# A change to a kernel

A Trainium2 kernel in raw Bass. Each change is traced through the code before it is run; then its result is given, and at the end why.

## The inputs

The reference program's inputs, by name, type and shape:

~~~text
x: float32 [16, 128, 256]
ctx_2048: float32 [16, 128, 256]
L0_attn_wq: float32 [256, 256]
L0_attn_wk: float32 [256, 256]
L0_attn_wv: float32 [256, 256]
L0_attn_wo: float32 [256, 256]
L0_attn_bern_u: float32 [1, 16]
L0_ffn_router_w: float32 [32, 256]
L0_ffn_e_bias: float32 [32]
L0_ffn_W_gate: float32 [32, 256, 128]
L0_ffn_W_up: float32 [32, 256, 128]
L0_ffn_W_down: float32 [32, 128, 256]
L0_ffn_shared_gate: float32 [256, 256]
L0_ffn_shared_up: float32 [256, 256]
L0_ffn_shared_down: float32 [256, 256]
L1_attn_W_key: float32 [64, 256]
L1_attn_W_value: float32 [64, 256]
L1_attn_W_output: float32 [256, 64]
L1_attn_W_shift: float32 [256, 256]
L1_attn_gate: float32 [256]
L1_attn_time_decay: float32 [64]
L1_attn_time_first: float32 [64]
L1_attn_ln_gamma: float32 [256]
L1_attn_ln_beta: float32 [256]
L1_ffn_router_w: float32 [256, 8]
L1_ffn_gate_up_w: float32 [8, 256, 256]
L1_ffn_down_w: float32 [8, 128, 256]
L1_ffn_shared_gate_w: float32 [256, 128]
L1_ffn_shared_up_w: float32 [256, 128]
L1_ffn_shared_down_w: float32 [128, 256]
~~~

## The kernel

This version passes the check below. Parts that the changes do not touch are left out, as marked.

~~~python
from contextlib import ExitStack
import concourse.bass as bass
from concourse import mybir
F32 = mybir.dt.float32
I32 = mybir.dt.int32
U32 = mybir.dt.uint32
ALU = mybir.AluOpType
ACT = mybir.ActivationFunctionType
AX = mybir.AxisListType
NB, T, D = 16, 128, 256
KT = D // 128
EPS = 1e-5
# ... lines 13 to 74 left out
def await_count(eng, sem, count):
    if isinstance(count, int) and count <= 0:
        return
    eng.wait_ge(sem, count)
# ... lines 79 to 87 left out
    def did(self, ins):
        ins.then_inc(self.sem, 1)
        self.n += 1
    def sync(self, eng, but=0):
        await_count(eng, self.sem, self.base + self.n - but)
def buffer_uses(n, past=0):
    return lambda k, m: (n - k + past) // m + 1
def pipeline(eng, step, head, unroll, last_phase, count=None, per_step=0, total=NB,
             past=0, per_turn=None, begun=0, between=None):
# ... lines 97 to 114 left out
        count.base, count.n = base + turns * n0, 0
# ... lines 116 to 119 left out
def decoder_kernel(nc, A, out):
    with ExitStack() as ctx:
# ... lines 122 to 144 left out
        dve_chain, act_chain = Count(sem("dve_done")), Count(sem("act_done"))
# ... lines 146 to 229 left out
        scope.close()
        ctx.callback(scope.close)
        h_all = sb("h_all", [128, NB, D])
        m_hc = sb("m_hc", [128, 2, D])
        RING = 8
        wgu = sb("wgu", [128, EXS, KT, 2 * I0])
        wdn = sb("wdn", [128, EXS, D])
        m_wr = sb("m_wr", [128, KT, EX0])
        m_wgu = sb("m_wgu", [128, KT, 2 * SH0])
        m_wdn = sb("m_wdn", [128, KT, D])
        m_hT = sb("m_hT", [128, 2, KT, T])
        m_sig = sb("m_sig", [128, 2, SH0])
        m_hid = sb("m_hid", [128, 2, SH0])
        m_hidT = sb("m_hidT", [128, KT, T])
        m_bias = sb("m_bias", [128, EX0])
        RG = 4
        l_hT = h_all[:, :, :].rearrange("p (t b) c -> p t (b c)", t=KT).rearrange("p t (b c) -> p t b c", b=NB)
        r_score = sb("r_score", [128, 2, RG, EX0])
        r_own = sb("r_own", [128, RG, EX0])
        r_sc = sb("r_sc", [128, RG, EX0])
        r_hot = sb("r_hot", [128, RG, TOP0, EX0])
        r_t = sb("r_t", [128, RG, TOP0, EX0])
        r_g = [sb(f"r_g{i}", [128, RG, GROUPS]) for i in range(2)]
        r_pair = [sb(f"r_pair{i}", [128, RG, GROUPS, 2]) for i in range(2)]
# ... lines 254 to 260 stand in the diff
        r_chosen = sb("r_chosen", [128, RG, EX0])
        r_seen = sb("r_seen", [128, EX0])
        r_all = sb("r_all", [128, EX0])
        r_w = sb("r_w", [128, RG, TOP0])
        r_sum = sb("r_sum", [128, RG])
        r_k = [sb(f"r_k{i}", [128, RG, TOP0]) for i in range(3)]
        GB = 4
        both = sb("both", [128, NB * ROW + GB * TOP0 * D])
        rows = both[:, 0:NB * ROW].rearrange("p (b d) -> p b d", b=NB)
        g_y = both[:, NB * ROW:].rearrange("p (b k d) -> p b k d", b=GB, k=TOP0)
        m_slot = sb("m_slot", [128, NB, TOP0], U32)
        r_taken, m_logit_in_psum = (sem(x) for x in ("r_taken", "m_logit_in_psum"))
        XBUF = 4
        LOADS0, SENT0 = EX0 // 2 // XBUF, EX0 // 4
        GU = (1, 4)
        d_x = sb("d_x", [128, XBUF, ROW])
        d_xT = sb("d_xT", [128, 2, KT, CAP])
        d_sig = sb("d_sig", [CAP, I0])
        d_hid = sb("d_hid", [CAP, 2, I0])
        d_hidT = sb("d_hidT", [128, 2, CAP])
        YBUF = 8
        e_x = c_e[:, 1].rearrange("p a b c -> p (a b c)")[:, 0:2 * XBUF * ROW].rearrange("p (q a d) -> p q a d", q=XBUF, a=2)
        e_y = c_e[0:CAP, 0].rearrange("p a b c -> p (a b c)")[:, 0:YBUF * D].rearrange("p (a b) -> p a b", a=YBUF)
        d_own = sb("d_own", [CAP, 2, TOP0])
# ... lines 285 to 294 left out
        (m_h_ready, m_hT_in_psum, m_hT_ready, m_gu_in_psum, m_sig_ready, m_hid_ready, m_hidT_in_psum,
         m_hidT_ready, m_out_in_psum, m_s_ready, m_hot_ready, m_rank_in_psum, m_slot_ready, rows_sent) = (
            sem(x) for x in (
                "m_h_ready", "m_hT_in_psum", "m_hT_ready", "m_gu_in_psum", "m_sig_ready", "m_hid_ready",
                "m_hidT_in_psum", "m_hidT_ready", "m_out_in_psum", "m_s_ready", "m_hot_ready",
# ... lines 300 to 376 left out
        def stats(dve, count, b, ready=None, way=0):
# ... lines 378 to 381 left out
        def stats_part(dve, count, b, part, ready=None, way=0):
# ... lines 383 to 385 left out
            elif part == 1:
# ... lines 387 to 391 left out
        def pool_rstd(pool, b, done, stats_of=None, ready=None):
            await_count(pool, stats_of or stats_ready, done + b + 1)
# ... lines 394 to 478 left out
        def attn_scalar(act):
            nc.scalar.preload_act_table_set("natural_log_exp_and_others")
            count = act_chain
            def step(n, u, uses):
                p0, p1 = u % 2, (u - 1) % 2
                if live(n, 4):
                    await_count(act, a_o_in_psum, n - 5)
                    for q in range(4):
                        act.wait_ge(a_pT_in_psum, 4 * (n - 4) + q + 1)
                        nc.scalar.copy(a_pT[:, p0, 4 * q:4 * q + 4, :].rearrange("p h c -> p (h c)"),
                                       bank[0:NK0, 4 + q, :]).then_inc(a_pT_ready, 1)
                if live(n, 2):
                    act.wait_ge(a_qkT_in_psum, n - 1)
                    await_count(act, a_s_in_psum, n - 3)
                    nc.scalar.copy(a_qT[:, p0].rearrange("p t c -> p (t c)"),
                                   bank[:, 3, 0:KT * T]).then_inc(a_qT_ready, 1)
                if live(n, 0):
# ... lines 496 to 498 left out
                    nc.scalar.copy(a_hT[:, p0], src).then_inc(a_hT_ready, 1)
                    nc.scalar.copy(a_hTk[:, p0, :, 0:SINK], src[:, :, 0:SINK]).then_inc(a_hT_ready, 1)
                    nc.scalar.copy(a_hTk[:, p0, :, SINK:NK0], src[:, :, REC0:T]).then_inc(a_hT_ready, 1)
# ... lines 502 to 505 left out
                if live(n, 1):
                    act.wait_ge(a_qkv_in_psum, n)
                    await_count(act, a_vp_ready, 2 * (n - VBUF))
                    nc.scalar.copy(a_v[:, (u - 1) % VBUF, :], bank[0:NK0, 2, 0:D]).then_inc(a_v_ready, 1)
# ... lines 510 to 517 left out
        def attn_vector(dve):
            count = dve_chain
            def step(n, u, uses):
# ... lines 521 to 583 left out
                if live(n, 1):
# ... lines 585 to 589 left out
                    half = HD0 // 2
                    for c, s in ((0, half), (half, 0)):
                        count.did(nc.vector.tensor_tensor(
                            rot[:, :, c:c + half], raw[:, :, s:s + half],
                            rope_sin[:, c:c + half].unsqueeze(1).to_broadcast([128, heads, half]),
# ... lines 595 to 647 left out
        def weigh(pe, b, par, den, pv):
            for half in range(2):
                for j in range(4):
                    w = half_ones[:, par, :] if den else c_vT[:, b % 2, half, 2 * j + par, :]
                    mm = nc.tensor.matmul(
                        bank[32 * j:32 * j + 32, pv, den * D:den * D + D], w,
                        c_e[:, b % 2, par, j, half * D:half * D + D],
                        start=(par == 0 and den == 0 and half == 0), stop=(par == 1 and half == 1),
                        tile_position=(0, 32 * j), skip_group_check=True)
            return mm
        def cross0_tensor(pe, done):
            S = cross
            def scores(t, par):
                pe.wait_ge(S["k_ready"], 2 * t + 1 + par)
                pe.wait_ge(S["qm_ready"], 2 * t + 1 + par)
                for mh in range(2):
                    for j in range(4):
                        if mh == 0:
                            if par == 0 and j < 2:
                                await_count(pe, S["max_ready"], HX * (t - 1) + 7 + j)
                            elif par == 0:
                                await_count(pe, S["e_ready"], HX * (t - 3) + 5 + j - 2)
                            elif j < 2:
# ... lines 671 to 678 left out
                        if mh == 1:
                            mm.then_inc(S["s_in_psum"], 1)
            def scores_T(t, par):
                b = t - 2
                if par == 0:
                    pe.wait_ge(S["q1_ready"], b + 1)
                for half in range(2):
                    for j in range(4):
                        if half == 0:
                            if par == 0 and j < 2:
                                await_count(pe, S["e_ready"], HX * (b - 1) + 7 + j)
                            elif par == 0:
                                await_count(pe, S["max_ready"], min(HX * t + 1 + j - 2, HX * NB))
                            elif j < 2:
                                await_count(pe, S["e_ready"], HX * b + 3 + j)
                            else:
                                await_count(pe, S["max_ready"], min(HX * t + 5 + j - 2, HX * NB))
                        mm = nc.tensor.matmul(
                            bank[:, ring0(t, 4 + 8 * par + j), half * D:half * D + D],
                            head_rows(c_k[:, b % 4, par, half * 128:half * 128 + 128], j),
                            head_rows(c_q1[:, b % 2, par, :], j), start=True, stop=True,
                            tile_position=(32 * j, 0))
                        if half == 1:
                            mm.then_inc(S["sT_in_psum"], 1)
# ... lines 703 to 709 stand in the diff
                            bank[:, 3, par * D + mh * 128:par * D + mh * 128 + 128],
                            c_max[:, t % 2, par, mh, :], ident)
                mm.then_inc(S["mT_in_psum"], 1)
            pe.wait_ge(a_pT_ready, 4 * NB)
            pe.wait_ge(a_qk_ready, NB)
# ... lines 715 to 725 stand in the diff
                    pe.wait_ge(S["vT_ready"], 2 * (t - 2))
                    pe.wait_ge(S["e_ready"], HX * (t - 3) + 4)
                    if t == 3:
# ... lines 729 to 744 stand in the diff
                    pe.wait_ge(S["e_ready"], HX * (t - 3) + 8)
                    weigh(pe, t - 3, 1, 0, 0)
# ... lines 747 to 756 stand in the diff
                if j == 0:
                    await_count(act, cross["pv_done"], c - 1)
                nc.scalar.activation(c_e[:, b % 2, par, j, :], bank[:, banks[j], :], ACT.Exp,
                                     scale=scale).then_inc(cross["e_ready"], 1)
        def inverse_log(act, c, pv):
            act.wait_ge(cross["pv_done"], c + 1)
            await_count(act, cross["att_ready"], c)
            act_chain.did(nc.scalar.activation(c_inv[:, :], bank[:, pv, D:2 * D], ACT.Ln))
        def inverse(act):
            act_chain.sync(act)
# ... lines 767 to 773 stand in the diff
                    act.wait_ge(S["mT_in_psum"], t)
                    await_count(act, S["q1_ready"], t - 1)
                    nc.scalar.copy(c_mx[:, :], bank[:, 3, :]).then_inc(S["mx_ready"], 1)
                if 4 <= t < NB + 4:
                    inverse(act)
                if t == 2:
                    act.wait_ge(slots_zero, 16 * 9)
                if 2 <= t < NB + 2:
# ... lines 782 to 799 stand in the diff
            nc.vector.tensor_tensor(c_att[:, :], bank[:, pv, 0:D], c_inv[:, :],
                                    ALU.mult).then_inc(cross["att_ready"], 1)
        def cross0_vector(dve, done):
            S, count = cross, dve_chain
            def row_max(t, par, j):
                dve.wait_ge(S["s_in_psum"], HX * t + 4 * par + j + 1)
                if par == 0 and j == 0:
                    dve.wait_ge(pad_ready, 3)
                    await_count(dve, S["mT_in_psum"], t - 1)
                at = parity_rows(par, j)
                nc.vector.tensor_reduce(
                    c_max[:, t % 2, par, :, at:at + 1],
# ... lines 812 to 818 stand in the diff
                        if t < NB:
                            row_max(t, par, j)
                        if b >= 0 and par == 0 and j == 1:
                            attend(dve, b, b, 0, done)
                        if b >= 0 and par == 1 and j < 3:
                            if j == 0:
                                dve.wait_ge(x_ready, done + b + 1)
                            else:
                                count.sync(dve)
                            stats_part(dve, count, b, j)
# ... lines 829 to 839 stand in the diff
            hold(pool)
            pick = c_vT_in[:, b % 2].rearrange("p a (j o c) -> p a j o c", o=2, c=DX)
            for odd in range(2):
                nc.gpsimd.tensor_copy(
                    c_vT[:, b % 2].rearrange("p a (j o) c -> p a j o c", o=2)[
                        :, :, :, odd, DX * odd:DX * odd + DX],
                    pick[:, :, :, odd, :]).then_inc(cross["vT_ready"], 1)
        def residual(pool, b, c):
            pool.wait_ge(cross["att_ready"], c + 1)
            nc.gpsimd.tensor_tensor(x_sb[:, b, :], c_att[:, :], x_sb[:, b, :], ALU.add).then_inc(x_ready, 1)
        def cross0_prepare(pool, b):
            S, count = cross, pool_chain
            if b == 0:
                pool.wait_ge(const_loaded, 16)
            pool.wait_ge(S["ctx_in"][b % 2], 16 * (b // 2 + 1))
            await_count(pool, S["sT_in_psum"], HX * (b - 3))
            for par in range(2):
                nc.gpsimd.tensor_scalar(
                    c_k[:, b % 4, par, :], c_ctx[:, b % 2, :], table("parity")[:, par:par + 1],
                    table("one_row")[:, par:par + 1], ALU.mult, ALU.add).then_inc(S["k_ready"], 1)
            pool.wait_ge(rstd_ready, NB + b + 1)
            count.did(nc.gpsimd.tensor_tensor(c_rm[:, b % 2, :], rstd[:, b:b + 1].to_broadcast([128, 2]),
                                              table("parity"), ALU.mult))
# ... lines 863 to 866 left out
            await_count(pool, S["s_in_psum"], HX * (b - 1))
            await_count(pool, S["q1_ready"], b - 1)
            for par in range(2):
                nc.gpsimd.tensor_scalar(
                    c_qm[:, b % 2, par, :], x_sb[:, b, :], c_rm[:, b % 2, par:par + 1],
                    c_nm[:, b % 2, par:par + 1], ALU.mult, ALU.add).then_inc(S["qm_ready"], 1)
        def cross0_gpsimd(pool, rdone):
            S = cross
            for t in range(NB + 5):
                if 1 <= t <= NB:
                    pool.wait_ge(S["mx_ready"], t)
                    pool.wait_ge(S["qm_ready"], 2 * t)
                    await_count(pool, S["sT_in_psum"], HX * (t - 2))
                    nc.gpsimd.tensor_tensor(
                        c_q1[:, (t - 1) % 2].rearrange("p o m -> p (o m)"),
                        c_qm[:, (t - 1) % 2].rearrange("p o m -> p (o m)"), c_mx[:, :],
                        ALU.subtract).then_inc(S["q1_ready"], 1)
                if 4 <= t < NB + 4:
                    residual(pool, t - 4, t - 4)
                if 2 <= t + 1 < NB:
                    cross0_prepare(pool, t + 1)
                if 2 <= t < NB + 2:
                    weights_padded(pool, t - 2, t - 2)
# ... lines 890 to 904 stand in the diff
            nc.gpsimd.tensor_scalar(rows[:, b, 0:D], x_sb[:, b, :], moments[:, b, 0:1], rstd[:, b:b + 1],
                                    ALU.subtract, ALU.mult).then_inc(m_h_ready, 1)
        def load_context(sp, b, c, used):
            S = cross
            await_count(sp, *used)
            sp.dma_start(c_ctx[:, b % 2, :], A["context"][b]).then_inc(S["ctx_in"][b % 2], 16)
        def load_contextT(sp, b, c):
            S = cross
            await_count(sp, S["vT_ready"], 2 * (c - 1))
            sp.dma_start(c_vT_in[:, b % 2],
                         A["contextT"][b].rearrange("(a p) t -> p a t", p=128)).then_inc(S["vT_in"][b % 2], 16)
        def cross0_sync(sp):
            for t in range(NB + 1):
                if t < NB:
                    load_context(sp, t, t, (cross["k_ready"], 2 * (t - 1)))
                if t >= 1:
                    load_contextT(sp, t - 1, t - 1)
                if t == 1:
                    sp.wait_ge(x_ready, NB)
                    load_router_inputs(sp)
                if t == 3:
                    zero_slots(sp)
                if t == 4:
# ... lines 928 to 931 left out
        def cross1_tensor(pe, done):
            S = cross
            def scores_T(t, par):
# ... lines 935 to 938 left out
                for half in range(2):
                    for j in range(4):
                        if half == 0:
                            if par == 0 and j == 1:
                                pe.wait_ge(S["ss_ready"], min(t, NB))
                            elif par == 0:
                                if b:
                                    pe.wait_ge(S["e_ready"], HX * (c - 1) + (4 if j == 0 else 3 + j))
                            elif j == 0:
# ... lines 948 to 951 left out
                        mm = nc.tensor.matmul(
                            bank[:, ring1(t, 5 * par + j), half * D:half * D + D],
                            head_rows(c_kn[:, b % 2, half * 128:half * 128 + 128], j),
                            head_rows(c_qn[:, b % 2, par, :], j), start=True, stop=True,
                            tile_position=(32 * j, 0))
                        if half == 1:
# ... lines 958 to 963 left out
            for t in range(NB + 9):
# ... lines 965 to 974 left out
                if 3 <= t < NB + 3:
                    pe.wait_ge(S["vT_ready"], 2 * (NB + t - 2))
                    pe.wait_ge(S["e_ready"], HX * (NB + t - 3) + 4)
                    if t == 3:
                        pe.wait_ge(x_ready, done)
# ... lines 980 to 997 left out
            for g in range(NB // RG):
                shared_down(pe, g, done + NB)
                if g + 2 < NB // RG:
                    shared_gate_up(pe, g + 2)
        def cross1_scalar(act):
            S, count = cross, act_chain
            for t in range(NB + 9):
                if t == NB + 4:
                    nc.scalar.preload_act_table(ACT.Sigmoid)
# ... lines 1007 to 1031 left out
        def cross1_vector(dve, done, rdone):
# ... lines 1033 to 1035 left out
            for t in range(NB + LG + 8):
# ... lines 1037 to 1045 left out
                if b >= 0:
                    attend(dve, b, NB + b, 4, done)
# ... lines 1048 to 1062 left out
                if b >= 0:
                    dve.wait_ge(x_ready, done + b + 1)
# ... lines 1065 to 1091 left out
                    nc.gpsimd.tensor_tensor(c_sq[:, D:2 * D], c_ctx[:, t % 2, :], c_ctx[:, t % 2, :],
                                            ALU.mult).then_inc(S["sqc_ready"], 1)
                    pool.wait_ge(S["h_ready"], t + 1)
                    pool.wait_ge(S["sqc_ready"], t + 1)
                    nc.gpsimd.tensor_tensor(c_sq[:, 0:D], c_h[:, t % 2, :], c_h[:, t % 2, :],
                                            ALU.mult).then_inc(S["sq_ready"], 1)
                if 4 <= t < NB + 4:
                    residual(pool, t - 4, NB + t - 4)
                if 2 <= t < NB + 2:
                    weights_padded(pool, t - 2, NB + t - 2)
                if 5 <= t < NB + 5:
                    pool_rstd(pool, t - 5, rdone + NB)
                if t == LG + 9:
                    pool.wait_ge(back_to_ready, 2)
                    pool.wait_ge(slots_zero, 16 * 14)
                if t >= LG + 9:
                    send_rows(pool, t - LG - 9)
        def cross1_sync(sp):
            for t in range(NB + 1):
                if t < NB:
                    load_context(sp, t, NB + t, (cross["unit_ready"], 3 * (t - 1)))
                if t >= 1:
                    load_contextT(sp, t - 1, NB + t - 1)
        def turn_rows0(pe, t, r):
# ... lines 1116 to 1122 stand in the diff
        def route_logits0(pe, r):
            if r == 0:
                pe.wait_ge(m_w_loaded, 16 * 4)
            pe.wait_ge(m_hT_ready, r + 1)
            for i in range(KT):
                mm = nc.tensor.matmul(bank[:, 3, D:D + EX0], l_hT[:, i, r, :], m_wr[:, i, :],
# ... lines 1129 to 1139 stand in the diff
                                 r_chosen[:, b:b + 1, :].to_broadcast([128, RG - 1 - b, EX0]),
                                 start=False, stop=False)
            nc.tensor.matmul(m_ranks, ones, r_seen[:, :].unsqueeze(1).to_broadcast([128, RG, EX0]),
                             start=False, stop=True).then_inc(m_rank_in_psum, 1)
        def gate_up0(pe, i):
            g, c = i // 2, i % 2
            pe.wait_ge(m_hT_ready, RG * g + RG)
            await_count(pe, m_hid_ready, i - 1)
            for up in range(2):
                for k in range(KT):
                    mm = nc.tensor.matmul(bank[:, 4 + 2 * c + up, :],
                                          m_wgu[:, k, up * SH0 + c * 128:up * SH0 + c * 128 + 128],
                                          l_hT[:, k, RG * g:RG * g + RG, :], start=(k == 0), stop=(k == KT - 1))
            mm.then_inc(m_gu_in_psum, 1)
        def down0(pe, g, done):
            pe.wait_ge(m_hid_ready, 2 * g + 2)
            for q in range(2 * g, 2 * g + 2):
                await_count(pe, x_ready, done + 2 * (q - 1))
                for i in range(2):
                    b = 2 * (q % 2) + i
                    for c in range(2):
                        mm = nc.tensor.matmul(bank[:, 1 + q % 2, i * D:i * D + D], m_hid0[:, g % 2, c, b * T:b * T + T],
                                              m_wdn[:, c, :], start=(c == 0), stop=(c == 1))
                mm.then_inc(m_out_in_psum, 1)
        def keep_hT0(act, r):
            act.wait_ge(m_hT_in_psum, r + 1)
            nc.scalar.copy(l_hT[:, :, r, :], bank[:, 3, 0:D].rearrange("p (t c) -> p t c", t=KT)
                           ).then_inc(m_hT_ready, 1)
        def exp_scores(g):
            return g < NB // RG - 1
        def keep_scores(act, r):
            g = r // RG
            act.wait_ge(m_logit_in_psum, r + 1)
            await_count(act, m_hot_ready, g - 1)
# ... lines 1174 to 1181 stand in the diff
            nc.scalar.activation(m_sig0[:, i % 2, :], bank[:, 4 + 2 * (i % 2), :], ACT.Sigmoid).then_inc(m_sig_ready, 1)
        def hidden0(dve, i):
            count = dve_chain
            g, c = i // 2, i % 2
            dve.wait_ge(m_sig_ready, i + 1)
            await_count(dve, m_out_in_psum, 2 * (g - 1))
            count.did(nc.vector.tensor_tensor(m_sig0[:, c, :], bank[:, 4 + 2 * c, :], m_sig0[:, c, :], ALU.mult))
            count.sync(dve)
            nc.vector.tensor_tensor(m_hid0[:, g % 2, c, :], bank[:, 5 + 2 * c, :], m_sig0[:, c, :],
                                    ALU.mult).then_inc(m_hid_ready, 1)
        def add0(dve, q):
            dve.wait_ge(m_out_in_psum, q + 1)
            nc.vector.tensor_tensor(x_sb[:, 2 * q:2 * q + 2, :].rearrange("p b d -> p (b d)"), bank[:, 1 + q % 2, :],
                                    x_sb[:, 2 * q:2 * q + 2, :].rearrange("p b d -> p (b d)"),
                                    ALU.add).then_inc(x_ready, 2)
        def route0(dve, g, part):
            count = dve_chain
            tt, ts = nc.vector.tensor_tensor, nc.vector.tensor_scalar
            iota = table("iota32")
            high, low = (x[:, :, :, :] for x in r_pair)
            best, second = r_g[0][:, :, :], r_g[1][:, :, :]
            of = r_sc[:, :, :].rearrange("p b (g c) -> p b g c", c=EX0 // GROUPS)
            rank, slot, over = (x[:, :, :] for x in r_k)
            at = bass.ds(RG * g, RG)
            def seq(ins):
                count.did(ins)
                count.sync(dve)
            def top8(src):
                for b in range(RG):
                    count.did(nc.vector.max(r_top[:, b, :], src[:, b, :]))
                count.sync(dve)
                for b in range(RG):
                    if b == 0:
                        hold(dve)
                    count.did(nc.vector.max_index(r_topi[:, b, :], r_top[:, b, :], src[:, b, :]))
                count.sync(dve)
                seq(nc.vector.tensor_copy(r_pick[:, :, :], r_topi[:, :, 0:TOP0]))
            if part == 0:
                dve.wait_ge(m_s_ready, RG * g + RG)
                kept = r_score[:, g % 2]
                if exp_scores(g):
                    seq(ts(r_own[:, :, :], kept, 1.0, None, ALU.add))
                    seq(nc.vector.reciprocal(r_own[:, :, :], r_own[:, :, :]))
# ... lines 1225 to 1234 stand in the diff
                seq(tt(low[:, :, :, 0], low[:, :, :, 0], low[:, :, :, 1], ALU.max))
                seq(tt(second, second, low[:, :, :, 0], ALU.max))
                seq(tt(best, best, second, ALU.add))
            elif part == 1:
                hold(dve)
                top8(best)
            elif part == 2:
                await_count(dve, m_hot_ready, g)
                seq(tt(r_hot[:, :, 0:TOPG, 0:GROUPS],
                       iota[:, 0:GROUPS].unsqueeze(1).unsqueeze(2).to_broadcast([128, RG, TOPG, GROUPS]),
                       r_pick[:, :, 0:TOPG].unsqueeze(3).to_broadcast([128, RG, TOPG, GROUPS]), ALU.is_equal))
                seq(nc.vector.tensor_reduce(best, r_hot[:, :, 0:TOPG, 0:GROUPS].rearrange("p b k g -> p b g k"),
                                            AX.X, ALU.add))
                seq(tt(of, of, best.unsqueeze(3).to_broadcast([128, RG, GROUPS, EX0 // GROUPS]), ALU.mult))
                seq(ts(r_sc[:, :, :], r_sc[:, :, :], 0.0, None, ALU.add))
            elif part == 3:
                hold(dve)
                top8(r_sc)
            elif part == 4:
                seq(tt(r_hot[:, :, :, :], iota.unsqueeze(1).unsqueeze(2).to_broadcast([128, RG, TOP0, EX0]),
                       r_pick[:, :, :].unsqueeze(3).to_broadcast([128, RG, TOP0, EX0]), ALU.is_equal))
                seq(tt(r_t[:, :, 0:2, :], r_hot[:, :, 0:2, :], r_hot[:, :, 2:4, :], ALU.add))
                tt(r_chosen[:, :, :], r_t[:, :, 0, :], r_t[:, :, 1, :], ALU.add).then_inc(m_hot_ready, 1)
            elif part == 5:
                dve.wait_ge(m_hot_ready, g + 1)
                seq(tt(r_t[:, :, :, :], r_hot[:, :, :, :],
                       r_own[:, :, :].unsqueeze(2).to_broadcast([128, RG, TOP0, EX0]), ALU.mult))
                seq(nc.vector.tensor_reduce(r_w[:, :, :], r_t[:, :, :, :], AX.X, ALU.add))
                seq(nc.vector.tensor_reduce(r_sum[:, :], r_w[:, :, :], AX.X, ALU.add))
                seq(ts(r_sum[:, :], r_sum[:, :], 1e-20, None, ALU.add))
                seq(nc.vector.reciprocal(r_sum[:, :], r_sum[:, :]))
                seq(ts(r_sum[:, :], r_sum[:, :], 2.5, None, ALU.mult))
                count.did(tt(rows[:, at, D:D + TOP0], r_w[:, :, :],
                             r_sum[:, :].unsqueeze(2).to_broadcast([128, RG, TOP0]), ALU.mult))
            elif part == 6:
                dve.wait_ge(m_rank_in_psum, g + 1)
                tt(r_t[:, :, :, :], r_hot[:, :, :, :], m_ranks.unsqueeze(2).to_broadcast([128, RG, TOP0, EX0]),
                   ALU.mult).then_inc(r_taken, 1)
                seq(nc.vector.tensor_reduce(r_all[:, :], r_chosen[:, :, :].rearrange("p b e -> p e b"), AX.X, ALU.add))
                seq(tt(r_seen[:, :], r_seen[:, :], r_all[:, :], ALU.add))
            else:
                dve.wait_ge(r_taken, g + 1)
                seq(nc.vector.tensor_reduce(rank, r_t[:, :, :, :], AX.X, ALU.add))
                count.did(ts(over, rank, float(CAP), DROPPED, ALU.is_ge, ALU.mult))
                seq(nc.vector.scalar_tensor_tensor(slot.rearrange("p b k -> p (b k)"),
                                                   r_pick[:, :, :].rearrange("p b k -> p (b k)"), float(CAP),
                                                   rank.rearrange("p b k -> p (b k)"), ALU.mult, ALU.add))
                seq(tt(slot, slot, over, ALU.add))
# ... lines 1283 to 1291 stand in the diff
                pool.wait_ge(back_to_ready, 1)
            pool.wait_ge(m_slot_ready, b // RG + 1)
            pool.wait_ge(m_h_ready, b + 1)
            for k in range(TOP0):
                pool.indirect_dma_start(
                    out=xp_dram, out_offset=bass.IndirectOffsetOnAxis(ap=m_slot[:, b, k:k + 1], axis=0),
                    in_=rows[:, b, :], in_offset=None, bounds_check=SLOTS - 1,
                    oob_is_err=False).then_inc(rows_sent, 16)
        def expert_tensor(pe):
            def step(n, u, uses):
                if live(n, 0, EX0):
                    pe.wait_ge(d_x_in[n // 2 % XBUF], 16 * (n // 2 // XBUF + 1))
                    await_count(pe, d_xT_ready, n)
                    for t in range(KT):
                        mm = nc.tensor.transpose(bank[:, 0, t * CAP:(t + 1) * CAP],
                                                 e_x[0:CAP, n // 2 % XBUF, n % 2, t * 128:(t + 1) * 128],
                                                 ident[0:CAP, 0:CAP])
                    mm.then_inc(d_xT_in_psum, 1)
                if live(n, 1, EX0):
                    pe.wait_ge(d_xT_ready, n)
                    pe.wait_ge(ring_in[(u - 1) % RING], 32 * uses(1, RING))
                    await_count(pe, d_hid_ready, n - 2)
                    for t in range(KT):
# ... lines 1315 to 1331 left out
        def expert_scalar(act):
            def step(n, u, uses):
                if live(n, 0, EX0):
                    act.wait_ge(d_xT_in_psum, n + 1)
                    await_count(act, d_gu_in_psum, n - 1)
                    nc.scalar.copy(d_xT[:, u % 2].rearrange("p t c -> p (t c)"),
                                   bank[:, 0, 0:KT * CAP]).then_inc(d_xT_ready, 1)
                if live(n, 2, EX0):
                    act.wait_ge(d_hidT_in_psum, n - 1)
                    await_count(act, d_y_in_psum, n - 3)
                    nc.scalar.copy(d_hidT[:, u % 2, :], bank[:, 2, 0:CAP]).then_inc(d_hidT_ready, 1)
                if live(n, 1, EX0):
                    act.wait_ge(d_gu_in_psum, n)
                    await_count(act, d_hid_ready, n - 1)
                    nc.scalar.activation(d_sig[:, :], bank[0:CAP, GU[(u - 1) % 2], 0:I0],
                                         ACT.Sigmoid).then_inc(d_sig_ready, 1)
# ... lines 1348 to 1420 left out
        def shift_tensor(pe, done):
            def step(n, u, uses):
                p1 = (u - 1) % 2
                if live(n, 5):
                    pe.wait_ge(f_state_ready, n - 4)
                    await_count(pe, x_ready, done + n - 5)
# ... lines 1427 to 1461 left out
            pe.wait_ge(x_ready, done)
# ... lines 1463 to 1472 left out
        def shift_scalar(act, done):
            count = act_chain
            def step(n, u, uses):
# ... lines 1476 to 1488 left out
                if live(n, 3):
                    act.wait_ge(f_zT_in_psum, n - 2)
                    await_count(act, f_kv_in_psum, n - 3)
                    nc.scalar.copy(f_zT[:, :, :].rearrange("p t c -> p (t c)"),
                                   bank[:, 2, 0:D]).then_inc(f_zT_ready, 1)
                if live(n, 1):
# ... lines 1495 to 1497 left out
                    half = T // 2
                    nc.scalar.copy(f_hT[:, p1, :, half:T + half], src).then_inc(f_hT_ready, 1)
                    nc.scalar.copy(f_hT[:, p1, :, 0:half], src[:, :, half:T]).then_inc(f_hT_ready, 1)
            nc.scalar.preload_act_table_set("natural_log_exp_and_others")
            act.wait_ge(x_ready, done)
# ... lines 1503 to 1514 left out
        def shift_vector(dve, done, rdone):
            count = dve_chain
            def step(n, u, uses):
# ... lines 1518 to 1555 left out
                if live(n, 5) and not live(n, 0):
                    dve.wait_ge(x_ready, done + n - 4)
                    stats(dve, count, n - 5)
                if live(n, 5) and live(n, 0):
                    dve.wait_ge(x_ready, done + n - 4)
# ... lines 1561 to 1580 left out
            tt, ts = nc.vector.tensor_tensor, nc.vector.tensor_scalar
            dve.wait_ge(f_gate_exp, 1)
            seq(ts(f_gate[:, 1, :], f_gate[:, 0, :], -1.0, 1.0, ALU.mult, ALU.add))
            for t in range(KT):
                count.did(tt(f_wshift[:, t, :], f_wshift[:, t, :], f_gate[:, 0, :], ALU.mult))
                count.did(tt(f_keep[:, t, :], ident, f_gate[:, 1, t * 128:(t + 1) * 128], ALU.mult))
# ... lines 1587 to 1594 left out
        def shift_gpsimd(pool, done, rdone):
# ... lines 1596 to 1631 left out
            nc.tensor.matmul(l_ranks, table("before"), l_chosen[:, :, :], start=True, stop=False)
# ... lines 1633 to 1641 left out
        def shared_gate_up(pe, g):
            pe.wait_ge(l_hT_ready, RG * g + RG)
            await_count(pe, l_hid_ready, g - 1)
            for half in range(2):
                for t in range(KT):
                    mm = nc.tensor.matmul(bank[:, 6 * (g % 2) + half, :], wgu[:, EX1, t, half * I1:half * I1 + I1],
                                          l_hT[:, t, RG * g:RG * g + RG, :], start=(t == 0), stop=(t == KT - 1))
            mm.then_inc(l_gu_in_psum, 1)
        def shared_down(pe, g, done):
            pe.wait_ge(l_hid_ready, g + 1)
            for q in range(2 * g, 2 * g + 2):
                await_count(pe, x_ready, done + 2 * (q - 1))
# ... lines 1654 to 1658 left out
        def keep_hT(act, r):
            act.wait_ge(l_hT_in_psum, r + 1)
            nc.scalar.copy(l_hT[:, :, r, :], bank[:, 3, 0:D].rearrange("p (t c) -> p t c", t=KT)
                           ).then_inc(l_hT_ready, 1)
        def keep_logits(act, r):
            act.wait_ge(l_logit_in_psum, r + 1)
            await_count(act, l_hot_ready, r // LG - 1)
            nc.scalar.copy(l_logit[:, r // LG % 2, r % LG, :], bank[:, 3, D:D + EX1]).then_inc(l_logit_ready, 1)
# ... lines 1667 to 1670 left out
        def pick_probs(act, g):
# ... lines 1672 to 1676 left out
            else:
                nc.scalar.activation(l_prob[:, :, :], r_top[:, 0:LG, 0:TOP1], ACT.Sigmoid).then_inc(l_prob_ready, 1)
        def shared_sigmoid(act, g):
            act.wait_ge(l_gu_in_psum, g + 1)
            await_count(act, l_hid_ready, g)
            nc.scalar.activation(l_sig[:, :], bank[:, 6 * (g % 2), :], ACT.Sigmoid).then_inc(l_sig_ready, 1)
# ... lines 1683 to 1687 left out
        def top_picks(dve, g):
# ... lines 1689 to 1691 left out
            logit = l_logit[:, g % 2]
            for b in range(LG):
                ins = nc.vector.max(r_top[:, b, :], logit[:, b, :])
# ... lines 1695 to 1699 left out
            for b in range(LG):
                if b == 0:
                    hold(dve)
                count.did(nc.vector.max_index(r_topi[:, b, :], r_top[:, b, :], logit[:, b, :]))
# ... lines 1704 to 1767 left out
        def plan_vector(dve):
            count = dve_chain
            tt, stt = nc.vector.tensor_tensor, nc.vector.scalar_tensor_tensor
# ... lines 1771 to 1774 left out
            seq(tt(l_over[:, :, :], l_totals.unsqueeze(2).to_broadcast([128, EX1, NB]),
# ... lines 1776 to 1779 left out
            seq(tt(l_past[:, :, :], table("tile").unsqueeze(2).to_broadcast([128, TILES1, EX1]),
# ... lines 1781 to 1783 left out
            seq(tt(l_past[:, :, :], l_past[:, :, :],
# ... lines 1785 to 1825 left out
        def tile_scalar(act):
            for n in range(TILES1 + 3):
                c = EX0 + n
                if n < TILES1:
                    act.wait_ge(d_xT_in_psum, c + 1)
                    act.wait_ge(d_gu_in_psum, c - 1)
                    nc.scalar.copy(t_xT[:, c % 2].rearrange("p t c -> p (t c)"),
                                   bank[:, XT[c % 2], 0:D]).then_inc(d_xT_ready, 1)
                if live(n, 1, TILES1):
                    act.wait_ge(d_gu_in_psum, c)
                    act.wait_ge(d_hid_ready, c - 2)
                    nc.scalar.activation(t_sig[:, (c - 1) % 2, :], bank[:, 6 + (c - 1) % 2, 0:I1],
                                         ACT.Sigmoid).then_inc(d_sig_ready, 1)
                if live(n, 2, TILES1):
                    act.wait_ge(d_hidT_in_psum, c - 1)
                    act.wait_ge(d_y_in_psum, c - 3)
                    nc.scalar.copy(t_hidT[:, c % 2, :], bank[:, HIDT[c % 2], 0:T]
# ... lines 1843 to 1868 left out
        def combine_vector(dve, done):
            dve.wait_ge(x_ready, done)
# ... lines 1871 to 2077 left out
~~~

## The check

Each version is built for the chip and then run in the instruction-level simulator with its race detector on. The run must end, and the outputs must be finite and agree with the reference within bounds. A version can fail by a data race, a semaphore race, a deadlock, NaN or inf, wrong values, a read of memory that it has not written, or a refusal by the build. The simulator fills memory that was never written with NaN and refuses most reads of bytes that still belong to an earlier tile. The race detector takes semaphore waits and drains, with what follows from them, as order. Queue order serves between TensorE's matmuls and transposes, except in the row-tile case below; on another engine it does not order a compute instruction's write after an earlier compute instruction's read, whatever the distance. It also counts as data races, when nothing orders them, two engines on one PSUM bank and 32-partition quadrant, reads included; two matmuls from different row tiles of one tiling mode into one bank and quadrant; and two Pool instructions in which different Q7 cores both read or both write the same 16 partitions, the cores being counted from each operand's start partition. A wait on an engine's compute instruction covers its earlier compute instructions. Most reads of SBUF or PSUM bytes last written under another tensor's name are refused, padding included.

## Change 1, to the kernel above

~~~diff
--- before.py
+++ after.py
@@ -254,7 +254,7 @@
         m_ranks = bank[:, 3, D + EX0:D + EX0 + RG * EX0].rearrange("p (b e) -> p b e", e=EX0)
         m_sig0 = c_e[:, 0].rearrange("p a b c -> p (a b c)")[:, 0:1024].rearrange("p (a c) -> p a c", a=2)
         m_hid0 = c_e[:, 0].rearrange("p a b c -> p (a b c)")[:, 1024:3072].rearrange("p (g a c) -> p g a c", g=2, a=2)
-        HIDDEN0 = ({NB + 4: 0, NB + 5: 2, NB + 6: 3, NB + 7: 4, NB + 8: 5, NB + 9: 6, NB + 10: 7}, {NB + 4: 1})
+        HIDDEN0 = ({NB + 4: 0, NB + 5: 2, NB + 6: 3, NB + 7: 4, NB + 8: 5, NB + 9: 6}, {NB + 4: 1})
         r_top = sb("r_top", [128, RG, 8])
         r_topi = sb("r_topi", [128, RG, 8], U32)
         r_pick = sb("r_pick", [128, RG, TOP0])
@@ -703,7 +703,7 @@
             def maxima(t):
                 pe.wait_ge(S["max_ready"], HX * t + HX)
                 await_count(pe, S["mx_ready"], t)
-                await_count(pe, m_s_ready, t - 6)
+                await_count(pe, m_s_ready, t - 5)
                 for par in range(2):
                     for mh in range(2):
                         mm = nc.tensor.transpose(
@@ -715,11 +715,11 @@
             pe.wait_ge(a_v_ready, NB)
             pe.wait_ge(a_oT_ready, NB)
             pe.wait_ge(pad_ready, 3)
-            for t in range(NB + 11):
+            for t in range(NB + 10):
                 if t < NB:
                     scores(t, 0)
                 if ranked_at(t):
-                    rank_rows0(pe, t, (t - RG - 10) // RG)
+                    rank_rows0(pe, t, (t - RG - 9) // RG)
                 if 2 <= t < NB + 2:
                     scores_T(t, 0)
                 if 3 <= t < NB + 3:
@@ -729,16 +729,16 @@
                         pe.wait_ge(x_ready, done)
                     await_count(pe, S["att_ready"], t - 3)
                     weigh(pe, t - 3, 0, 0, 0)
-                if 7 <= t < NB + 7:
-                    turn_rows0(pe, t, t - 7)
+                if 6 <= t < NB + 6:
+                    turn_rows0(pe, t, t - 6)
                 if t < NB:
                     scores(t, 1)
                 if 3 <= t < NB + 3:
                     weigh(pe, t - 3, 0, 1, 0)
                 if t == NB + 3:
                     gate_up0(pe, 0)
-                if 7 <= t < NB + 7:
-                    route_logits0(pe, t - 7)
+                if 6 <= t < NB + 6:
+                    route_logits0(pe, t - 6)
                 if 2 <= t < NB + 2:
                     scores_T(t, 1)
                 if 3 <= t < NB + 3:
@@ -747,10 +747,11 @@
                     weigh(pe, t - 3, 1, 1, 0).then_inc(S["pv_done"], 1)
                 if t < NB:
                     maxima(t)
-                if t in (NB + 5, NB + 7, NB + 9, NB + 10):
-                    down0(pe, (t - NB - 4) // 2, done + NB)
+                if t in (NB + 5, NB + 7, NB + 9):
+                    down0(pe, (t - NB - 5) // 2, done + NB)
                 if NB + 3 <= t < NB + 10:
                     gate_up0(pe, t - NB - 2)
+            down0(pe, 3, done + NB)
         def exps(act, b, c, banks, par, scale):
             for j in range(4):
                 act.wait_ge(cross["sT_in_psum"], HX * c + 4 * par + j + 1)
@@ -767,7 +768,7 @@
             nc.scalar.activation(c_inv[:, :], c_inv[:, :], ACT.Exp, scale=-1.0).then_inc(cross["inv_ready"], 1)
         def cross0_scalar(act):
             S = cross
-            for t in range(NB + 11):
+            for t in range(NB + 10):
                 if 4 <= t < NB + 4:
                     inverse_log(act, t - 4, 0)
                 if 1 <= t <= NB:
@@ -782,18 +783,18 @@
                     exps(act, t - 2, t - 2, [ring0(t, 4 + j) for j in range(4)], 0, DX ** -0.5)
                 if t == NB + 3:
                     nc.scalar.preload_act_table(ACT.Sigmoid)
-                if t == NB + 6:
-                    sigmoid0(act, 3)
-                if 7 <= t < NB + 7:
-                    keep_hT0(act, t - 7)
+                    first_of_last(act)
+                if 6 <= t < NB + 6:
+                    keep_hT0(act, t - 6)
                 if t in (NB + 3, NB + 4):
                     sigmoid0(act, t - NB - 3)
-                if 7 <= t < NB + 7:
-                    keep_scores(act, t - 7)
-                if t == NB + 5 or t >= NB + 7:
+                if 6 <= t < NB + 6:
+                    keep_scores(act, t - 6)
+                if t >= NB + 5:
                     sigmoid0(act, t - NB - 3)
                 if 2 <= t < NB + 2:
                     exps(act, t - 2, t - 2, [ring0(t, 12 + j) for j in range(4)], 1, DX ** -0.5)
+            sigmoid0(act, 7)
         def attend(dve, b, c, pv, done):
             dve.wait_ge(cross["inv_ready"], c + 1)
             await_count(dve, x_ready, done + b)
@@ -812,7 +813,7 @@
                     bank[:, ring0(t, 8 * par + j), :].rearrange("p (a m) -> p a m", a=2),
                     AX.X, ALU.max).then_inc(S["max_ready"], 1)
             count.did(nc.vector.memset(r_seen[:, :], 0.0))
-            for t in range(NB + 11):
+            for t in range(NB + 10):
                 b = t - 4 if t < NB + 4 else -1
                 for par in range(2):
                     for j in range(4):
@@ -829,11 +830,12 @@
                     route0_at(dve, t, par)
                     if t in HIDDEN0[par]:
                         hidden0(dve, HIDDEN0[par][t])
-                if t in (NB + 6, NB + 8, NB + 10):
+                if t in (NB + 6, NB + 8):
                     add0(dve, t - NB - 6)
                     add0(dve, t - NB - 5)
-            add0(dve, 6)
-            add0(dve, 7)
+            hidden0(dve, 7)
+            for q in range(4, 8):
+                add0(dve, q)
         def weights_padded(pool, b, c):
             pool.wait_ge(cross["vT_in"][b % 2], 16 * (c // 2 + 1))
             await_count(pool, cross["pv_done"], c - 1)
@@ -890,15 +892,15 @@
                 if 5 <= t:
                     pool_rstd(pool, t - 5, rdone + NB)
                     scaled_row(pool, t - 5, rdone + NB)
-                if 15 <= t < 15 + RG:
-                    send_slots(pool, t - 15)
+                if RG + 10 <= t < RG + 10 + RG + 1:
+                    send_slots(pool, t - RG - 10)
                 if t == 1:
                     pool.wait_ge(x_ready, NB)
                     nc.gpsimd.memset(g_y[:, :, :, :], 0.0).then_inc(y_zero, 1)
                     nc.gpsimd.tensor_copy(rows[:, :, D + TOP0:D + 2 * TOP0],
                                           table("back_to").rearrange("p (b k) -> p b k", k=TOP0)
                                           ).then_inc(back_to_ready, 1)
-            for b in range(RG, NB):
+            for b in range(RG + 1, NB):
                 send_slots(pool, b)
         def scaled_row(pool, b, done):
             pool.wait_ge(rstd_ready, done + b + 1)
@@ -1116,7 +1118,7 @@
             pe.wait_ge(m_h_ready, r + 1)
             pe.wait_ge(cross["mx_ready"], min(t, NB))
             await_count(pe, m_s_ready, r)
-            await_count(pe, r_taken, (t - RG - 6) // RG)
+            await_count(pe, r_taken, (t - RG - 5) // RG)
             for i in range(KT):
                 mm = nc.tensor.transpose(bank[:, 3, i * T:(i + 1) * T], rows[:, r, i * 128:(i + 1) * 128], ident)
             mm.then_inc(m_hT_in_psum, 1)
@@ -1129,11 +1131,11 @@
                                       start=(i == 0), stop=(i == KT - 1))
             mm.then_inc(m_logit_in_psum, 1)
         def ranked_at(t):
-            return t >= RG + 10 and t % RG == 2 and t <= NB + 10
+            return t >= RG + 9 and t % RG == 1 and t <= NB + 9
         def rank_rows0(pe, t, g):
             pe.wait_ge(m_hot_ready, g + 1)
             pe.wait_ge(cross["mx_ready"], min(t, NB))
-            pe.wait_ge(m_s_ready, min(t - 7, NB))
+            pe.wait_ge(m_s_ready, min(t - 6, NB))
             nc.tensor.matmul(m_ranks, table("before"), r_chosen[:, :, :], start=True, stop=False)
             for b in range(RG - 1):
                 nc.tensor.matmul(m_ranks[:, b + 1:RG, :], ones,
@@ -1174,8 +1176,15 @@
             kept, logit = r_score[:, g % 2, r % RG, :], bank[:, 3, D:D + EX0]
             if exp_scores(g):
                 nc.scalar.activation(kept, logit, ACT.Exp, scale=-1.0).then_inc(m_s_ready, 1)
+            elif r % RG == 0:
+                nc.scalar.copy(kept, logit).then_inc(m_s_ready, 1)
             else:
                 nc.scalar.activation(kept, logit, ACT.Sigmoid).then_inc(m_s_ready, 1)
+        def first_of_last(act):
+            kept = r_score[:, (NB // RG - 1) % 2, 0, :]
+            act.wait_ge(m_s_ready, NB - RG + 1)
+            act_chain.did(nc.scalar.activation(kept, kept, ACT.Sigmoid))
+            act_chain.sync(act)
         def sigmoid0(act, i):
             act.wait_ge(m_gu_in_psum, i + 1)
             await_count(act, m_hid_ready, i - 1)
@@ -1225,10 +1234,9 @@
                 else:
                     seq(nc.vector.tensor_copy(r_own[:, :, :], kept))
                 seq(tt(r_sc[:, :, :], r_own[:, :, :], m_bias[:, :].unsqueeze(1).to_broadcast([128, RG, EX0]), ALU.add))
-                pairs = r_sc[:, :, :].rearrange("p b (g h c) -> p b g h c", h=2, c=2)
-                for h in range(2):
-                    count.did(tt(high[:, :, :, h], pairs[:, :, :, h, 0], pairs[:, :, :, h, 1], ALU.max))
-                    count.did(tt(low[:, :, :, h], pairs[:, :, :, h, 0], pairs[:, :, :, h, 1], ALU.min))
+                pairs = r_sc[:, :, :].rearrange("p b (g c) -> p b g c", c=2)
+                for out, op in ((high, ALU.max), (low, ALU.min)):
+                    count.did(tt(out.rearrange("p b g h -> p b (g h)"), pairs[:, :, :, 0], pairs[:, :, :, 1], op))
                 count.sync(dve)
                 count.did(tt(best, high[:, :, :, 0], high[:, :, :, 1], ALU.max))
                 count.did(tt(second, high[:, :, :, 0], high[:, :, :, 1], ALU.min))
@@ -1283,9 +1291,9 @@
                 seq(ts(rows[:, at, D + 2 * TOP0:ROW], slot, 1.0, None, ALU.add))
                 ts(m_slot[:, at, :], slot, float(SLOTS), None, ALU.min).then_inc(m_slot_ready, 1)
         def route0_at(dve, t, half):
-            g = (t - RG - 7) // RG
-            if t >= RG + 7 and g < NB // RG:
-                route0(dve, g, 2 * ((t - RG - 7) % RG) + half)
+            g = (t - RG - 6) // RG
+            if t >= RG + 6 and g < NB // RG:
+                route0(dve, g, 2 * ((t - RG - 6) % RG) + half)
         def send_slots(pool, b):
             if b == 0:
                 pool.wait_ge(slots_zero, 16 * 14)
~~~

### Trace

1. Hunks in order.
 - `HIDDEN0` loses its entry for hidden part 7.
 - `maxima` waits `m_s_ready` at t-5.
 - The PE loop is 26 trips. Rank group is (t-13)//4, rows turn and route at r = t-6, `down0` runs at t = 21, 23, 25 and once after the loop.
 - The ACT loop is 26 trips. `keep_hT0`/`keep_scores` run at r = t-6, `first_of_last` at t = 19, `sigmoid0` placement changes, and `sigmoid0(7)` moves out.
 - The DVE loop is 26 trips. `add0` runs at 22 and 24; `hidden0(7)` and adds 4 to 7 follow the loop.
 - Pool `send_slots` runs at t = 14..18 for b = 0..4, then 5..15.
 - The `r_taken` wait, `ranked_at` and the `m_s_ready` wait in `rank_rows0` shift by one.
 - `keep_scores` copies raw logits for r = 12; `first_of_last` is new.
 - The pair max/min are merged into two instructions. `route0_at` shifts by one.

2. First trip, t = 6. `turn_rows0(pe, 6, 0)` waits `m_h_ready` 1. Pool gives it at its t = 5, from `scaled_row(0)`. PE already needs `k_ready` from Pool's t = 5 (`cross0_prepare(6)`) for `scores(6, 0)`. Does Pool t = 5 wait on PE t = 6? It needs `mx_ready` 5, `att_ready` 2 and `s_in_psum` HX*5, all fed by PE up to t = 4 or DVE/ACT at t = 5. No cycle.

3. Bank 3 holds maxima (512 columns), turned rows, logits and ranks. At t = 6 the turn waits `mx_ready` 6, so ACT has read maxima(5). `maxima(6)` waits `m_s_ready` 1, which is `keep_scores(0)` on ACT t = 6. That needs `route_logits0(0)`, issued on PE before `maxima(6)`. At t = 15, `m_s_ready` 10 is r = 9, ACT t = 15. Every ACT read of the bank precedes the overwrite.

4. Ranks: `ranked_at` gives t = 13, 17, 21, 25, g = 0..3. At t = 13 `rank_rows0` waits `m_hot_ready` 1; part 4 of g = 0 runs when (t-10)%4 = 2, at DVE t = 12. It waits `m_s_ready` 7, from ACT t = 12. DVE part 6 at t = 13 reads `m_ranks` and increments `r_taken`. Can PE write bank 3 during that read? `turn_rows0(13, 7)` waits `r_taken` (13-9)//4 = 1, before both the turn and the logits. `maxima(13)` follows. At t = 17 the value is 2, at t = 21 it is 3. The last turn is at 21, and `down0(3)` later waits `m_hid_ready` 8, which DVE posts after part 6 of t = 25. Closed.

5. Could that exchange deadlock? DVE t = 13, par 0 needs `scores(13, 0)`, issued before the rank, and `m_rank_in_psum` 1. The rank needs `mx_ready` 13: ACT t = 13 after `maxima(12)`, `pv_done` 10 and `att_ready` 9, all from trip 12. PE then proceeds to `scores(13, 1)`, which DVE par 1 consumes. No cycle.

6. Route group g = 0 starts at DVE t = 10 and waits `m_s_ready` 4, given at ACT t = 9. Group 3 starts at t = 22 and waits 16, given by `keep_scores(15)` at ACT t = 21. Part 7 of group 3 is at t = 25, par 1, the last trip of 26.

7. `first_of_last`. r = 12 is kept at ACT t = 18 by a copy, `m_s_ready` 13. At t = 19, after the last `Ln` and `Exp` of `inverse` and after the Sigmoid preload, `act.wait_ge(m_s_ready, NB - RG + 1)` is 13 and already postable, so the ACT read-after-write is ordered. It can not wait on a later trip: r = 13 comes after. The address is `r_score[:, 1, 0]`, the same as g = 3, r%4 = 0. Does DVE see raw logits? It waits 16; `keep_scores(13)` to `(15)` stand later on ACT, and a wait on an engine's compute instruction covers its earlier compute instructions; `act_chain.sync` also holds ACT. r = 11 at t = 17 still uses `Exp`, its table unswitched; r = 13 at 19 uses Sigmoid after the preload. The Trainium skill's page "ScalarE: Activation LUTs" puts copy in every table set. DVE's earlier read of slot 1 (g = 1, t = 14) is ordered by `m_hot_ready` 2 for r = 12.

8. Gate-up, sigmoid, hidden. PE issues `gate_up0` 0 and 1 at t = 19, then 2..7 at t = 20..25. ACT issues sigmoid 0 at 19, 1 at 20, 2 at 21, up to 6 at 25, 7 after. DVE has hidden 0 and 1 at 20, 2..6 at 21..25, 7 after. `gate_up0(4)` at t = 22 waits hid 3, from DVE 21. `gate_up0(7)` waits hid 6, from `hidden0(5)` at 24. `sigmoid0(7)` waits gu 8 and hid 6. Each index occurs once, in order.

9. Down and add. `down0` gives (t-21)//2 = 0, 1, 2. `down0(0)` needs hid 2 (DVE 20). `add0(0)`, `(1)` at 22 meet out 1, 2. `down0(1)` at 23 needs hid 4 (DVE 22) and x_ready +2, +4. Adds 2, 3 run at 24. `down0(2)` at 25 needs hid 6 and +6, +8. After the loop DVE does `hidden0(7)` (out 4, sig 8), then `add0(4)` on out 5. `down0(3)` needs hid 8, then +10 and +12, from adds 4 and 5. Cycle? Add 4 needs only `down0(2)`. Adds 6 and 7 follow `down0(3)`. Closed. The `x_ready` increments of Pool and DVE are ordered: DVE waited `done + 16` at t = 19 before its first add.

10. `hidden0(4)` rewrites `m_hid0[:, 0]` after out 2, `hidden0(6)` the other half after out 4; both waits are printed. `m_sig0` reuse is held by hid i-1.

11. Slots. Part 7 of g = 0 is DVE t = 13, so Pool's b = 0 at t = 14 finds `m_slot_ready` 1. b = 4 at Pool t = 18 waits 2, from DVE t = 17, par 1. That DVE trip needs Pool only up to t = 17 (`x_ready` of row 13). PE 19 and 20 need rows of Pool 18 and 19; `scaled_row` precedes the sends. b = 5..15 follow, so 16 sends remain. Part 5's weights precede `m_slot_ready` on DVE.

12. Merged pairs: flat index g*2+h, elements 4g+2h+c, equal to the old `(g h c)`. `high` and `low` are whole contiguous tiles, so `(g h)` merges. The loop name `out` is local to `route0`, which does not use the kernel's `out` in the printed lines. `count.sync` still stands before the reads.

13. Weights: `m_w_loaded` 64 is now waited at PE t = 6. The loads begin at SP t = 1; part of the SP body at t = 4 is left out, so that one is not traced.

14. Weighing: no fault was found. The riskiest accesses are the in-place sigmoid of r = 12, closed by `act.wait_ge(m_s_ready, NB - RG + 1)` with DVE's wait for 16, and the bank 3 turn beside the rank read, closed by `await_count(pe, r_taken, (t - RG - 5) // RG)`. The forecast is that the check passes.

Verdict before the run: it passes the check (chance of passing: 88 in 100).

### Result

The version passed the check. It also gave the right result on a Trainium2 chip.

## Why change 1 passed

A near version deadlocked:

~~~text
DeadlockException: Deadlock detected!
simulate(): machine quiescent with 8 timeline(s) still parked — deadlock:
  The program has branches, so an instruction said to be still to come may never run.
  Core 0: DVE is stuck at I-10693 (EventSemaphore, just before kernel.py:1196): m_sig_ready (Sem184) is 7 and must be >= 8. Everything found on this core that adds to it has run; ACT I-7542 (Activation, kernel.py:1190) is the last in program order.
[cut]
~~~

From that version to this one:

~~~diff
--- before.py
+++ after.py
@@ -795,4 +795,5 @@
                 if 2 <= t < NB + 2:
                     exps(act, t - 2, t - 2, [ring0(t, 12 + j) for j in range(4)], 1, DX ** -0.5)
+            sigmoid0(act, 7)
         def attend(dve, b, c, pv, done):
             dve.wait_ge(cross["inv_ready"], c + 1)
~~~

Shortening the ACT loop to `range(NB + 10)`, trips 0 to 25, is where this could most easily break. In the loop `sigmoid0(act, t - NB - 3)` gives indices 0 and 1 at t = 19 and 20, then 2 to 6 at t = 21 to 25, so seven in all. The eighth comes only from `sigmoid0(act, 7)` after the loop. It pairs with `gate_up0` 7 on PE at t = 25 and with `hidden0(dve, 7)` after the DVE loop, which waits `dve.wait_ge(m_sig_ready, i + 1)`, that is 8. `down0(pe, 3, done + NB)` then waits `m_hid_ready` 8.

The near version lacks that one line. Its message shows DVE stuck with `m_sig_ready` at 7, needing 8, and everything found that adds to it already run. PE's tail is likely among the other parked timelines; the printed part names only DVE.

The deciding rule comes from the code and the message: each wait count needs increments that add up to at least that count. With the line present there is no cycle: `sigmoid0(7)` needs `m_gu_in_psum` 8 and `m_hid_ready` 6, the latter from `hidden0(5)` at t = 24. `add0` 4 and 5 need only `down0(2)`, and they free `down0(3)` before `add0` 6 and 7. The chip run was also right.

The trace in hindsight. The forecast was right. Step 8 decided it: "6 at 25, 7 after" for ACT, matched with `hidden0(7)` after the DVE loop; step 9 then closed the tail between `down0(3)` and the adds. Recounted: seven sigmoids in the loop plus one, eight waits in `hidden0`, and x_ready +10 and +12 met by adds 4 and 5. Step 13 rested on left-out lines, the router weight loads; the result settles that the earlier wait on `m_w_loaded` is met. It also settles the reshaped pairs of step 12 and the in-place sigmoid of step 7.

To carry over. When a software-pipelined loop is cut by a trip, count for each engine the indices run inside the loop plus those after it, and check that every stage's semaphore reaches the last waited value, in an order in which the tails can feed each other.
